# A change to a kernel

A Trainium2 kernel in raw Bass. Each change is traced through the code before it is run; then its result is given, and at the end why.

## The reference

~~~python
import numpy as np
import jax
import jax.numpy as jnp
def _softmax(x, axis=-1):
    return jax.nn.softmax(x, axis=axis)
def _gelu(x):
    return jax.nn.gelu(x, approximate=True)
def _silu(x):
    return jax.nn.silu(x)
def _sigmoid(x):
    return jax.nn.sigmoid(x)
def _layernorm(x, axis=-1, eps=1e-05):
    m = jnp.mean(x, axis=axis, keepdims=True)
    v = jnp.var(x, axis=axis, keepdims=True)
    return (x - m) / jnp.sqrt(v + eps)
def _scatter_add(tgt, idx, src, axis=0):
    return tgt.at[idx].add(src)
def _segment_sum(src, seg, n):
    return jax.ops.segment_sum(src, seg, n)
kernel_name = 'mk_cond_resid_d2_seqx_r4_fd4b69'
def setup_inputs(seed: int=0):
    np.random.seed(seed)
    _w = jnp.asarray
    def _rec_inputs():
        import jax
        import jax.numpy as jnp
        _rk = jax.random.key(seed)
        x = -0.000125 + 0.9999 * jax.random.normal(jax.random.fold_in(_rk, 1), (4, 512, 256), jnp.float32)
        _lenS = 512 - jax.random.randint(jax.random.fold_in(_rk, 7), (4,), 0, max(1, 512 // 4) + 1, jnp.int32)
        _lenS2 = 512 - jax.random.randint(jax.random.fold_in(_rk, 8), (4,), 0, max(1, 512 // 4) + 1, jnp.int32)
        cond_1024 = 0.00513981 + 1.0024 * jax.random.normal(jax.random.fold_in(_rk, 11), (4, 256), jnp.float32)
        return (x, cond_1024)
    x, cond_1024 = _rec_inputs()
    def _L0_cond_setup():
        import jax, jax.numpy as jnp
        import numpy as np
        IN_FEATURES = 256
        OUT_FEATURES = 256
        BATCH = 32
        SEQ = 256
        EPS = 1e-08
        key = jax.random.key(seed)
        k1, k2, k3 = jax.random.split(key, 3)
        Efou = jax.random.normal(k1, (BATCH, SEQ, IN_FEATURES), dtype=jnp.float32)
        y = jax.random.normal(k2, (BATCH, IN_FEATURES), dtype=jnp.float32)
        weight = jax.random.normal(k3, (IN_FEATURES, OUT_FEATURES), dtype=jnp.float32)
        return {'Efou': Efou, 'y': y, 'weight': weight}
    _L0_cond_all = _L0_cond_setup()
    _L0_cond_in = {k: v for k, v in _L0_cond_all.items() if k in ('weight',)}
    del _L0_cond_all
    def _L1_cond_setup():
        import jax, jax.numpy as jnp
        import numpy as np
        N, T, D, H = (128, 128, 256, 256)
        key = jax.random.key(seed)
        k1, k2, k3, k4 = jax.random.split(key, 4)
        x = jax.random.normal(k1, (N, T, D), dtype=jnp.float32)
        h0 = jax.random.normal(k2, (N, H), dtype=jnp.float32)
        Wx = jax.random.normal(k3, (D, H), dtype=jnp.float32) / np.sqrt(D)
        Wh = jax.random.normal(k4, (H, H), dtype=jnp.float32) / np.sqrt(H)
        b = jnp.zeros((H,), dtype=jnp.float32)
        return {'x': x, 'h0': h0, 'Wx': Wx, 'Wh': Wh, 'b': b}
    _L1_cond_all = _L1_cond_setup()
    _L1_cond_in = {k: v for k, v in _L1_cond_all.items() if k in ('Wx', 'Wh', 'b')}
    del _L1_cond_all
    return {'x': x, 'cond_1024': cond_1024, 'L0_cond_weight': _L0_cond_in['weight'], 'L1_cond_Wx': _L1_cond_in['Wx'], 'L1_cond_Wh': _L1_cond_in['Wh'], 'L1_cond_b': _L1_cond_in['b']}
def reference(x, cond_1024, L0_cond_weight, L1_cond_Wx, L1_cond_Wh, L1_cond_b):
    import jax
    import jax.numpy as jnp
    def _L0_cond_ref(Efou, y, weight):
        import jax, jax.numpy as jnp
        import numpy as np
        IN_FEATURES = 256
        OUT_FEATURES = 256
        BATCH = 32
        SEQ = 256
        EPS = 1e-08
        scale = 1.0 / np.sqrt(np.float32(weight.shape[0]))
        ys = y * scale
        d = jax.lax.rsqrt(jnp.einsum('bi,io->bo', ys * ys, weight * weight) + EPS)
        out = jnp.einsum('bsi,io->bso', Efou * ys[:, None, :], weight) * d[:, None, :]
        return out
    def _L1_cond_ref(x, h0, Wx, Wh, b):
        import jax, jax.numpy as jnp
        import numpy as np
        N, T, D, H = (128, 128, 256, 256)
        xp = jnp.einsum('ntd,dh->nth', x, Wx) + b
        def step(prev_h, xp_t):
            next_h = jnp.tanh(xp_t + prev_h @ Wh)
            return (next_h, next_h)
        _, hs = jax.lax.scan(step, h0, jnp.swapaxes(xp, 0, 1))
        return jnp.swapaxes(hs, 0, 1)
    x = x + _L0_cond_ref(x, cond_1024, L0_cond_weight)
    x = x + _L1_cond_ref(x, cond_1024, L1_cond_Wx, L1_cond_Wh, L1_cond_b)
    return x
_drawn_inputs = setup_inputs
def setup_inputs(seed=0):
    import zlib
    import numpy as np
    out = dict(_drawn_inputs(seed))
    spreads = {'L1_cond_b': (0.0, 0.1)}
    factors = {}
    for name, (base, spread) in spreads.items():
        noise = np.random.default_rng([zlib.crc32(name.encode()), seed]).standard_normal(out[name].shape)
        drawn = base * np.exp(spread * noise) if base else spread * noise
        out[name] = jnp.asarray(drawn.astype(out[name].dtype))
    for name, factor in factors.items():
        out[name] = (out[name] * factor).astype(out[name].dtype)
    return out
~~~

## The kernel

This version passes the check below.

~~~python
from contextlib import ExitStack
import concourse.bass as bass
from concourse import mybir
F32 = mybir.dt.float32
BF16 = mybir.dt.bfloat16
ALU = mybir.AluOpType
ACT = mybir.ActivationFunctionType
P = 128
Q = 32
QUADS = P // Q
BANK = 512
EPS = 1e-8
DMA = 16
WINDOW = 7
FILL_EVEN, FILL_ODD, FILL_PIECE, FILL_TRANSPOSES = 640, 352, 32, 96
X_TRANSPOSE = 0
X_COPY = 1
LINEAR = (4, 6, 8, 10)
OUT_TRANSPOSE = 14
OUT_COPY, OUT_FREE = 15, 30
INPUT = (16, 18, 20, 22)
SEED_TAIL = (1, 2)
SEED_HEAD = (27, 28)
def build_cond_residual_rnn(nc, x, cond, w0, wx, wh, bias, out):
    B, T, D = x.shape
    HALVES = D // P
    L = P // B
    BLOCKS = T // L
    HL = L // 2
    PAD = (WINDOW - 1) * B
    SLOTS = L // 2
    assert HALVES == 2 and D == HALVES * P and T == BLOCKS * L and L % 4 == 0 and BLOCKS >= 4
    assert SEED_HEAD[0] // 2 + 1 - (WINDOW - 1) >= SLOTS // 2
    ctx = ExitStack()
    with ctx:
        def sb(name, shape, dtype=F32):
            return ctx.enter_context(nc.sbuf_tensor(name, shape, dtype))
        def bank(name):
            return ctx.enter_context(nc.psum_tensor(name, [P, BANK], F32))
        def sem(name):
            return ctx.enter_context(nc.semaphore(name))
        w0_sb = sb("w0_sb", [P, HALVES, D])
        wx_sb = sb("wx_sb", [P, HALVES, D])
        wh_sb = sb("wh_sb", [P, HALVES, D])
        w0_sq = sb("w0_sq", [P, HALVES, D])
        bias_rows = sb("bias_rows", [HALVES, P])
        bias_t = sb("bias_t", [P, HALVES])
        ident = sb("ident", [P, P])
        zeros = sb("zeros", [P, BANK], BF16)
        cond_rows = sb("cond_rows", [B, D])
        ys = sb("ys", [P, HALVES, B])
        ys_sq = sb("ys_sq", [P, HALVES, B])
        energy = sb("energy", [P, HALVES, B])
        minus_half = sb("minus_half", [P, HALVES, B])
        demod = sb("demod", [P, HALVES, B])
        tanh_probe = sb("tanh_probe", [1, 1])
        x_rows = sb("x_rows", [P, 2, D])
        x_t = sb("x_t", [P, HALVES, B, L])
        xs_t = sb("xs_t", [P, HALVES, B, L])
        lin_t = sb("lin_t", [P, HALVES, B, L])
        x2_next = sb("x2_next", [P, HALVES, B, L])
        x2_now = sb("x2_now", [P, HALVES, B, L])
        h_t = sb("h_t", [P, HALVES, PAD + L * B])
        sum_t = sb("sum_t", [P, HALVES, B, L])
        out_rows = sb("out_rows", [P, D])
        z = [[bank(f"z{half}_{parity}") for parity in ("even", "odd")] for half in range(HALVES)]
        rows_ps = bank("rows_ps")
        lin_ps = bank("lin_ps")
        input_ps = bank("input_ps")
        idle_ps = bank("idle_ps")
        xt_ps, out_ps = rows_ps[:, 0:D], rows_ps[:, D:2 * D]
        cond_ps = lin_ps[:, 0:HALVES * B]
        bias_ps = lin_ps[:, HALVES * B:HALVES * (B + 1)]
        energy_ps = input_ps[:, 0:HALVES * B]
        cond_loaded = sem("cond_loaded")
        w0_loaded = sem("w0_loaded")
        wx_loaded = sem("wx_loaded")
        wh_loaded = sem("wh_loaded")
        bias_loaded = sem("bias_loaded")
        x_first_loaded = sem("x_first_loaded")
        x_loaded = sem("x_loaded")
        zeros_set = sem("zeros_set")
        h_padded = sem("h_padded")
        ident_zeroed = sem("ident_zeroed")
        ident_ready = sem("ident_ready")
        minus_half_set = sem("minus_half_set")
        tanh_loaded = sem("tanh_loaded")
        cond_transposed = sem("cond_transposed")
        bias_ready = sem("bias_ready")
        ys_ready = sem("ys_ready")
        ys_sq_ready = sem("ys_sq_ready")
        w0_sq_ready = sem("w0_sq_ready")
        energy_summed = sem("energy_summed")
        energy_ready = sem("energy_ready")
        demod_ready = sem("demod_ready")
        z_opened = sem("z_opened")
        z_ready = [sem("z0_ready"), sem("z1_ready")]
        h_ready = [sem("h0_ready"), sem("h1_ready")]
        z_seeded = sem("z_seeded")
        x_transposed = sem("x_transposed")
        x_t_ready = sem("x_t_ready")
        xs_ready = sem("xs_ready")
        lin_summed = sem("lin_summed")
        lin_ready = sem("lin_ready")
        x2_ready = sem("x2_ready")
        x2_kept = sem("x2_kept")
        input_summed = sem("input_summed")
        sum_ready = sem("sum_ready")
        out_transposed = sem("out_transposed")
        out_rows_ready = sem("out_rows_ready")
        out_stored = sem("out_stored")
        assert X_TRANSPOSE < LINEAR[0] and LINEAR[-1] < OUT_TRANSPOSE < INPUT[0] and INPUT[-1] < SEED_HEAD[0]
        def blocks(engine, block):
            block(0, True, False)
            with nc.Fori(1, BLOCKS - 1, engines=(engine.engine,), hint_back_edge=True) as i:
                block(i, False, False)
            block(BLOCKS - 1, False, True)
        def token_rows(dram, t0):
            return dram[:, bass.ds(t0, L), :]
        def split_rows(w):
            return w.rearrange("(k p) n -> p k n", p=P)
        block_ctx = ctx.enter_context(nc.Block())
        @block_ctx.sync
        def _(sp):
            sp.dma_start(cond_rows[:], cond).then_inc(cond_loaded, DMA)
            sp.dma_start(x_rows[:, 1, :], token_rows(x, 0)).then_inc(x_first_loaded, DMA)
            sp.dma_start(bias_rows[:], bias.rearrange("(h p) -> h p", p=P)).then_inc(bias_loaded, DMA)
            sp.dma_start(x_rows[:, 0, :], token_rows(x, L)).then_inc(x_loaded, DMA)
            def load(i):
                sp.wait_ge(x_transposed, i + 2)
                sp.dma_start(x_rows[:, 0, :], token_rows(x, (i + 2) * L)).then_inc(x_loaded, DMA)
            def store(i):
                sp.wait_ge(out_rows_ready, i + 1)
                sp.dma_start(token_rows(out, i * L), out_rows[:]).then_inc(out_stored, DMA)
            load(0)
            with sp.Fori(1, BLOCKS - 2) as i:
                load(i)
                store(i - 1)
            for i in range(BLOCKS - 3, BLOCKS):
                store(i)
            sp.wait_ge(out_stored, DMA * BLOCKS)
        @block_ctx.gpsimd
        def _(pool):
            nc.gpsimd.memset(ident[:], 0.0).then_inc(ident_zeroed, 1)
            nc.gpsimd.memset(minus_half[:], -0.5).then_inc(minus_half_set, 1)
            pool.wait_ge(ident_zeroed, 1)
            nc.gpsimd.affine_select(out=ident[:], in_=ident[:], compare_op=ALU.not_equal, fill=1.0,
                                    base=0, pattern=[[-1, P]], channel_multiplier=1).then_inc(ident_ready, 1)
            nc.gpsimd.memset(h_t[:, :, 0:PAD], 0.0).then_inc(h_padded, 1)
            nc.gpsimd.memset(h_t[:, :, (L - 1) * B:PAD + (L - 1) * B], 0.0).then_inc(h_padded, 1)
            pool.dma_start(wh_sb[:], split_rows(wh)).then_inc(wh_loaded, DMA)
            pool.wait_ge(minus_half_set, 1)
            pool.wait_ge(energy_ready, 1)
            nc.gpsimd.tensor_tensor(demod[:], energy[:], minus_half[:], ALU.pow).then_inc(demod_ready, 1)
        @block_ctx.tensor
        def _(pe):
            def stream_zeros(columns):
                while columns > 0:
                    n = min(columns, BANK)
                    nc.tensor.matmul(idle_ps[0:Q, 0:n], zeros[:, 0:Q], zeros[:, 0:n], start=True, stop=True,
                                     tile_position=(0, 0))
                    columns -= n
            def transpose_x(slot):
                for k in range(HALVES):
                    last = nc.tensor.transpose(xt_ps[:, k * P:(k + 1) * P], x_rows[:, slot, k * P:(k + 1) * P],
                                               ident[:])
                last.then_inc(x_transposed, 1)
            def transpose_out():
                for half in range(HALVES):
                    last = nc.tensor.transpose(out_ps[:, half * P:(half + 1) * P],
                                               sum_t[:, half].rearrange("p b t -> p (b t)"), ident[:])
                last.then_inc(out_transposed, 1)
            def by_tiles(dst, weights, half, moving, **flags):
                for q in range(QUADS):
                    at = half * P + Q * q
                    last = nc.tensor.matmul(dst[Q * q:Q * (q + 1), :], weights[:, at:at + Q], moving,
                                            tile_position=(0, Q * q), **flags)
                return last
            PIECES = [(half, k) for half in range(HALVES) for k in range(HALVES)]
            def piece_of_product(dst, weights, tokens, half, k):
                return by_tiles(dst[:, half * P:(half + 1) * P], weights[:, k], half,
                                tokens[:, k].rearrange("p b t -> p (b t)"), start=(k == 0), stop=(k == HALVES - 1))
            def whole_product(dst, weights, tokens):
                for half, k in PIECES:
                    last = piece_of_product(dst, weights, tokens, half, k)
                return last
            pe.wait_ge(zeros_set, 1)
            for half in range(HALVES):
                for parity in range(2):
                    for q in range(QUADS):
                        last = nc.tensor.matmul(z[half][parity][Q * q:Q * (q + 1), 0:PAD + SLOTS * B], zeros[:, 0:Q],
                                                zeros[:, 0:PAD + SLOTS * B], start=True, stop=True,
                                                tile_position=(0, Q * q))
            last.then_inc(z_opened, 1)
            stream_zeros(1280)
            pe.wait_ge(ident_ready, 1)
            pe.wait_ge(cond_loaded, DMA)
            for k in range(HALVES):
                last = nc.tensor.transpose(cond_ps[:, k * B:(k + 1) * B], cond_rows[:, k * P:(k + 1) * P],
                                           ident[0:B, 0:B])
            last.then_inc(cond_transposed, 1)
            stream_zeros(1408)
            pe.wait_ge(x_first_loaded, DMA)
            transpose_x(1)
            stream_zeros(640)
            pe.wait_ge(ys_sq_ready, 1)
            pe.wait_ge(w0_sq_ready, 1)
            for half in range(HALVES):
                for k in range(HALVES):
                    last = by_tiles(energy_ps[:, half * B:(half + 1) * B], w0_sq[:, k], half, ys_sq[:, k],
                                    start=(k == 0), stop=(k == HALVES - 1))
            last.then_inc(energy_summed, 1)
            pe.wait_ge(bias_loaded, DMA)
            nc.tensor.transpose(bias_ps, bias_rows[:], ident[0:HALVES, 0:HALVES]).then_inc(cond_transposed, 1)
            stream_zeros(512)
            pe.wait_ge(bias_ready, 1)
            pe.wait_ge(xs_ready, 1)
            whole_product(lin_ps, w0_sb, xs_t).then_inc(lin_summed, 1)
            stream_zeros(6144)
            pe.wait_ge(wx_loaded, DMA)
            pe.wait_ge(x2_ready, 1)
            whole_product(input_ps, wx_sb, x2_next).then_inc(input_summed, 1)
            pe.wait_ge(wh_loaded, DMA)
            pe.wait_ge(h_padded, 2)
            stream_zeros(1536)
            pe.wait_ge(z_seeded, 2)
            ORDERS = ([(0, 0), (0, 1), (1, 0), (1, 1)], [(0, 0), (1, 0), (0, 1), (1, 1)])
            def block(i, first, last_block):
                for s in range(L):
                    if s in (SEED_TAIL[0] + 1, SEED_TAIL[1] + 1):
                        pe.wait_ge(z_seeded, 4 * i + 3 + SEED_TAIL.index(s - 1))
                    if not last_block and s in (SEED_HEAD[0] + 1, SEED_HEAD[1] + 1):
                        pe.wait_ge(z_seeded, 4 * i + 5 + SEED_HEAD.index(s - 1))
                    h_end = PAD + B * ((s - 1) % L + 1)
                    z_end = PAD + B * (s // 2 + 1)
                    waited = set()
                    for k, half in ORDERS[s % 2]:
                        if k not in waited:
                            pe.wait_ge(h_ready[k], i * L + s + 1)
                            waited.add(k)
                        last = by_tiles(z[half][s % 2][:, z_end - WINDOW * B:z_end], wh_sb[:, k], half,
                                        h_t[:, k, h_end - WINDOW * B:h_end], start=False, stop=True,
                                        skip_group_check=True)
                        if k == HALVES - 1:
                            last.then_inc(z_ready[half], 1)
                    if last_block and s == L - 1:
                        continue
                    fill = FILL_EVEN if s % 2 == 0 else FILL_ODD
                    if not last_block:
                        if s == X_TRANSPOSE:
                            pe.wait_ge(x_loaded, DMA * (i + 1))
                            transpose_x(0)
                            fill = FILL_TRANSPOSES
                        if s == LINEAR[0]:
                            pe.wait_ge(xs_ready, i + 2)
                        if s == INPUT[0]:
                            pe.wait_ge(x2_ready, i + 2)
                        if s in LINEAR:
                            last = piece_of_product(lin_ps, w0_sb, xs_t, *PIECES[LINEAR.index(s)])
                            fill = FILL_PIECE
                        if s in INPUT:
                            last = piece_of_product(input_ps, wx_sb, x2_next, *PIECES[INPUT.index(s)])
                            fill = FILL_PIECE
                        if s == LINEAR[-1]:
                            last.then_inc(lin_summed, 1)
                        if s == INPUT[-1]:
                            last.then_inc(input_summed, 1)
                    if not first and s == OUT_TRANSPOSE:
                        pe.wait_ge(sum_ready, 2 * i)
                        transpose_out()
                        fill = FILL_TRANSPOSES
                    stream_zeros(fill)
            blocks(pe, block)
            pe.wait_ge(sum_ready, 2 * BLOCKS)
            transpose_out()
        @block_ctx.vector
        def _(dve):
            def cut(tile, lo, hi):
                return tile[:].rearrange("p h b t -> p (h b) t")[:, :, lo:hi]
            def per_column(tile):
                return tile[:].rearrange("p h (b o) -> p (h b) o", o=1).broadcast_to([P, HALVES * B, L])
            def scale_x(n):
                dve.wait_ge(x_t_ready, n)
                nc.vector.tensor_tensor(cut(xs_t, 0, L), cut(x_t, 0, L), per_column(ys), ALU.mult)\
                    .then_inc(xs_ready, 1)
            def make_x2(n):
                dve.wait_ge(lin_summed, n)
                product = lin_ps[:, 0:D].rearrange("p (c t) -> p c t", t=L)
                nc.vector.tensor_tensor(cut(lin_t, 0, L), product, per_column(demod), ALU.mult).then_inc(lin_ready, 1)
                dve.wait_ge(lin_ready, n)
                nc.vector.tensor_tensor(cut(x2_next, 0, L), cut(lin_t, 0, L), cut(x_t, 0, L), ALU.add)\
                    .then_inc(x2_ready, 1)
            def keep_x2(lo, hi):
                nc.vector.tensor_copy(cut(x2_now, lo, hi), cut(x2_next, lo, hi)).then_inc(x2_kept, 1)
            def add_out(lo, hi):
                for half in range(HALVES):
                    h = h_t[:, half, PAD + B * lo:PAD + B * hi].rearrange("p (t b) -> p b t", b=B)
                    last = nc.vector.tensor_tensor(sum_t[:, half, :, lo:hi], x2_now[:, half, :, lo:hi], h, ALU.add)
                last.then_inc(sum_ready, 1)
            def seed(parity, lo, hi):
                for half in range(HALVES):
                    src = input_ps[:, half * P:(half + 1) * P].rearrange("p (b u v) -> p v u b", b=B, v=2)
                    dst = z[half][parity][:, PAD + B * lo // 2:PAD + B * hi // 2].rearrange("p (u b) -> p u b", b=B)
                    last = nc.vector.tensor_scalar(dst, src[:, parity, lo // 2:hi // 2], bias_t[:, half:half + 1],
                                                   None, ALU.add)
                last.then_inc(z_seeded, 1)
            def states_written(count):
                for ready in h_ready:
                    dve.wait_ge(ready, count)
            nc.vector.memset(zeros[:], 0.0).then_inc(zeros_set, 1)
            dve.wait_ge(cond_transposed, 1)
            nc.vector.tensor_scalar(ys[:].rearrange("p h b -> p (h b)"), cond_ps, float(D) ** -0.5,
                                    None, ALU.mult).then_inc(ys_ready, 1)
            dve.wait_ge(ys_ready, 1)
            nc.vector.tensor_tensor(ys_sq[:], ys[:], ys[:], ALU.mult).then_inc(ys_sq_ready, 1)
            for half in range(HALVES):
                nc.vector.tensor_copy(h_t[:, half, PAD + B * (L - 1):PAD + B * L],
                                      cond_ps[:, half * B:(half + 1) * B]).then_inc(h_ready[half], 1)
            dve.wait_ge(w0_loaded, DMA)
            nc.vector.tensor_tensor(w0_sq[:], w0_sb[:], w0_sb[:], ALU.mult).then_inc(w0_sq_ready, 1)
            scale_x(1)
            dve.wait_ge(energy_summed, 1)
            nc.vector.tensor_scalar(energy[:].rearrange("p h b -> p (h b)"), energy_ps, EPS, None,
                                    ALU.add).then_inc(energy_ready, 1)
            dve.wait_ge(cond_transposed, 2)
            nc.vector.tensor_copy(bias_t[:], bias_ps).then_inc(bias_ready, 1)
            dve.wait_ge(demod_ready, 1)
            make_x2(1)
            dve.wait_ge(x2_ready, 1)
            keep_x2(0, HL)
            keep_x2(HL, L)
            dve.wait_ge(z_opened, 1)
            dve.wait_ge(input_summed, 1)
            dve.wait_ge(bias_ready, 1)
            for parity in range(2):
                seed(parity, 0, HL)
            def block(i, first, last_block):
                if not first:
                    states_written(i * L + 1)
                    dve.wait_ge(x2_kept, 2 * i + 1)
                    add_out(HL, L)
                for parity, s in enumerate(SEED_TAIL):
                    states_written(i * L + s + 1)
                    seed(parity, HL, L)
                if not first:
                    dve.wait_ge(sum_ready, 2 * i)
                    keep_x2(HL, L)
                if not last_block:
                    scale_x(i + 2)
                    dve.wait_ge(x2_kept, 2 * i + 2)
                    make_x2(i + 2)
                states_written(i * L + HL + 1)
                if not first:
                    dve.wait_ge(out_transposed, i)
                add_out(0, HL)
                if not last_block:
                    dve.wait_ge(x2_ready, i + 2)
                    dve.wait_ge(sum_ready, 2 * i + 1)
                    keep_x2(0, HL)
                    dve.wait_ge(input_summed, i + 2)
                    for parity, s in enumerate(SEED_HEAD):
                        states_written(i * L + s + 1)
                        seed(parity, 0, HL)
            blocks(dve, block)
            states_written(T + 1)
            dve.wait_ge(x2_kept, 2 * BLOCKS)
            add_out(HL, L)
        @block_ctx.scalar
        def _(act):
            act.dma_start(w0_sb[:], split_rows(w0)).then_inc(w0_loaded, DMA)
            act.dma_start(wx_sb[:], split_rows(wx)).then_inc(wx_loaded, DMA)
            act.wait_ge(minus_half_set, 1)
            nc.scalar.activation(tanh_probe[:], minus_half[0:1, 0, 0:1], ACT.Tanh).then_inc(tanh_loaded, 1)
            def copy_x(n):
                act.wait_ge(x_transposed, n)
                nc.scalar.copy(x_t[:].rearrange("p h b t -> p (h b t)"), xt_ps).then_inc(x_t_ready, 1)
            def copy_out(n):
                act.wait_ge(out_transposed, n)
                nc.scalar.copy(out_rows[:], out_ps).then_inc(out_rows_ready, 1)
            copy_x(1)
            def block(i, first, last_block):
                for s in range(L):
                    h_at, z_at = PAD + B * s, PAD + B * (s // 2)
                    for half in range(HALVES):
                        act.wait_ge(z_ready[half], i * L + s + 1)
                        nc.scalar.activation(h_t[:, half, h_at:h_at + B], z[half][s % 2][:, z_at:z_at + B],
                                             ACT.Tanh).then_inc(h_ready[half], 1)
                    if not last_block and s == X_COPY:
                        copy_x(i + 2)
                    if not first and s == OUT_COPY:
                        copy_out(i)
                    if not first and s == OUT_FREE:
                        act.wait_ge(out_stored, DMA * i)
            blocks(act, block)
            copy_out(BLOCKS)
_INS = ["x", "cond_1024", "L0_cond_weight", "L1_cond_Wx", "L1_cond_Wh", "L1_cond_b"]
_OUTS = [((4, 512, 256), "float32")]
def kernel(**inputs):
    import numpy as _np
    import concourse.bacc as _bacc
    from concourse import mybir as _mybir
    from concourse.bass_utils import run_bass_kernel_spmd as _run
    nc = _bacc.Bacc("TRN2", target_bir_lowering=False, num_devices=1)
    arrays, args = {}, []
    for name in _INS:
        a = _np.ascontiguousarray(inputs[name])
        arrays[f"in_{name}_dram"] = a
        args.append(nc.dram_tensor(f"in_{name}_dram", a.shape, _mybir.dt.from_np(a.dtype), kind="ExternalInput").ap())
    for i, (shape, dtype) in enumerate(_OUTS):
        dt = _mybir.dt.from_np(_np.dtype(dtype))
        args.append(nc.dram_tensor(f"out_{i}_dram", shape, dt, kind="ExternalOutput").ap())
    build_cond_residual_rnn(nc, *args)
    r = _run(nc, [arrays], core_ids=[0])
    return r.results[0]["out_0_dram"]
~~~

## The check

Each version is built for the chip and then run in the instruction-level simulator with its race detector on. The run must end, and the outputs must be finite and agree with the reference within bounds. A version can fail by a data race, a semaphore race, a deadlock, NaN or inf, wrong values, a read of memory that it has not written, or a refusal by the build. The simulator fills memory that was never written with NaN and refuses most reads of bytes that still belong to an earlier tile. The race detector takes semaphore waits and drains, with what follows from them, as order. Queue order serves between TensorE's matmuls and transposes, except in the row-tile case below; on another engine it does not order a compute instruction's write after an earlier compute instruction's read, whatever the distance. It also counts as data races, when nothing orders them, two engines on one PSUM bank and 32-partition quadrant, reads included; two matmuls from different row tiles of one tiling mode into one bank and quadrant; and two Pool instructions in which different Q7 cores both read or both write the same 16 partitions, the cores being counted from each operand's start partition. A wait on an engine's compute instruction covers its earlier compute instructions. Most reads of SBUF or PSUM bytes last written under another tensor's name are refused, padding included.

## Change 1, to the kernel above

~~~diff
--- before.py
+++ after.py
@@ -12,7 +12,7 @@
 EPS = 1e-8
 DMA = 16
 WINDOW = 7
-FILL_EVEN, FILL_ODD, FILL_PIECE, FILL_TRANSPOSES = 640, 352, 32, 96
+FILL_EVEN, FILL_ODD, FILL_TRANSPOSES = 672, 352, 96
 X_TRANSPOSE = 0
 X_COPY = 1
 LINEAR = (4, 6, 8, 10)
@@ -43,7 +43,6 @@
         wx_sb = sb("wx_sb", [P, HALVES, D])
         wh_sb = sb("wh_sb", [P, HALVES, D])
         w0_sq = sb("w0_sq", [P, HALVES, D])
-        bias_rows = sb("bias_rows", [HALVES, P])
         bias_t = sb("bias_t", [P, HALVES])
         ident = sb("ident", [P, P])
         zeros = sb("zeros", [P, BANK], BF16)
@@ -69,8 +68,8 @@
         input_ps = bank("input_ps")
         idle_ps = bank("idle_ps")
         xt_ps, out_ps = rows_ps[:, 0:D], rows_ps[:, D:2 * D]
+        last_ps = [out_ps, lin_ps]
         cond_ps = lin_ps[:, 0:HALVES * B]
-        bias_ps = lin_ps[:, HALVES * B:HALVES * (B + 1)]
         energy_ps = input_ps[:, 0:HALVES * B]
         cond_loaded = sem("cond_loaded")
         w0_loaded = sem("w0_loaded")
@@ -86,7 +85,6 @@
         minus_half_set = sem("minus_half_set")
         tanh_loaded = sem("tanh_loaded")
         cond_transposed = sem("cond_transposed")
-        bias_ready = sem("bias_ready")
         ys_ready = sem("ys_ready")
         ys_sq_ready = sem("ys_sq_ready")
         w0_sq_ready = sem("w0_sq_ready")
@@ -124,7 +122,7 @@
         def _(sp):
             sp.dma_start(cond_rows[:], cond).then_inc(cond_loaded, DMA)
             sp.dma_start(x_rows[:, 1, :], token_rows(x, 0)).then_inc(x_first_loaded, DMA)
-            sp.dma_start(bias_rows[:], bias.rearrange("(h p) -> h p", p=P)).then_inc(bias_loaded, DMA)
+            sp.dma_start(bias_t[:], bias.rearrange("(h p) -> p h", p=P), allow_slow_non_contiguous=True).then_inc(bias_loaded, DMA)
             sp.dma_start(x_rows[:, 0, :], token_rows(x, L)).then_inc(x_loaded, DMA)
             def load(i):
                 sp.wait_ge(x_transposed, i + 2)
@@ -136,8 +134,10 @@
             with sp.Fori(1, BLOCKS - 2) as i:
                 load(i)
                 store(i - 1)
-            for i in range(BLOCKS - 3, BLOCKS):
-                store(i)
+            store(BLOCKS - 3)
+            store(BLOCKS - 2)
+            sp.wait_ge(out_rows_ready, BLOCKS + 1)
+            sp.dma_start(token_rows(out, (BLOCKS - 1) * L), out_rows[:]).then_inc(out_stored, DMA)
             sp.wait_ge(out_stored, DMA * BLOCKS)
         @block_ctx.gpsimd
         def _(pool):
@@ -165,10 +165,12 @@
                     last = nc.tensor.transpose(xt_ps[:, k * P:(k + 1) * P], x_rows[:, slot, k * P:(k + 1) * P],
                                                ident[:])
                 last.then_inc(x_transposed, 1)
+            def transpose_half(dst, half):
+                return nc.tensor.transpose(dst[:, half * P:(half + 1) * P],
+                                           sum_t[:, half].rearrange("p b t -> p (b t)"), ident[:])
             def transpose_out():
                 for half in range(HALVES):
-                    last = nc.tensor.transpose(out_ps[:, half * P:(half + 1) * P],
-                                               sum_t[:, half].rearrange("p b t -> p (b t)"), ident[:])
+                    last = transpose_half(out_ps, half)
                 last.then_inc(out_transposed, 1)
             def by_tiles(dst, weights, half, moving, **flags):
                 for q in range(QUADS):
@@ -180,9 +182,11 @@
             def piece_of_product(dst, weights, tokens, half, k):
                 return by_tiles(dst[:, half * P:(half + 1) * P], weights[:, k], half,
                                 tokens[:, k].rearrange("p b t -> p (b t)"), start=(k == 0), stop=(k == HALVES - 1))
-            def whole_product(dst, weights, tokens):
-                for half, k in PIECES:
-                    last = piece_of_product(dst, weights, tokens, half, k)
+            def half_products(dst, weights, tokens, k):
+                for half in range(HALVES):
+                    last = nc.tensor.matmul(dst[:, half * P:(half + 1) * P], weights[:, k, half * P:(half + 1) * P],
+                                            tokens[:, k].rearrange("p b t -> p (b t)"),
+                                            start=(k == 0), stop=(k == HALVES - 1), skip_group_check=True)
                 return last
             pe.wait_ge(zeros_set, 1)
             for half in range(HALVES):
@@ -202,7 +206,6 @@
             stream_zeros(1408)
             pe.wait_ge(x_first_loaded, DMA)
             transpose_x(1)
-            stream_zeros(640)
             pe.wait_ge(ys_sq_ready, 1)
             pe.wait_ge(w0_sq_ready, 1)
             for half in range(HALVES):
@@ -210,23 +213,24 @@
                     last = by_tiles(energy_ps[:, half * B:(half + 1) * B], w0_sq[:, k], half, ys_sq[:, k],
                                     start=(k == 0), stop=(k == HALVES - 1))
             last.then_inc(energy_summed, 1)
-            pe.wait_ge(bias_loaded, DMA)
-            nc.tensor.transpose(bias_ps, bias_rows[:], ident[0:HALVES, 0:HALVES]).then_inc(cond_transposed, 1)
-            stream_zeros(512)
-            pe.wait_ge(bias_ready, 1)
             pe.wait_ge(xs_ready, 1)
-            whole_product(lin_ps, w0_sb, xs_t).then_inc(lin_summed, 1)
-            stream_zeros(6144)
+            for k in range(HALVES):
+                last = half_products(lin_ps, w0_sb, xs_t, k)
+            last.then_inc(lin_summed, 1)
+            stream_zeros(1536)
             pe.wait_ge(wx_loaded, DMA)
-            pe.wait_ge(x2_ready, 1)
-            whole_product(input_ps, wx_sb, x2_next).then_inc(input_summed, 1)
+            for k in range(HALVES):
+                pe.wait_ge(x2_ready, k + 1)
+                last = half_products(input_ps, wx_sb, x2_next, k)
+            last.then_inc(input_summed, 1)
             pe.wait_ge(wh_loaded, DMA)
             pe.wait_ge(h_padded, 2)
-            stream_zeros(1536)
-            pe.wait_ge(z_seeded, 2)
+            stream_zeros(1024)
             ORDERS = ([(0, 0), (0, 1), (1, 0), (1, 1)], [(0, 0), (1, 0), (0, 1), (1, 1)])
             def block(i, first, last_block):
                 for s in range(L):
+                    if first and s < 2:
+                        pe.wait_ge(z_seeded, s + 1)
                     if s in (SEED_TAIL[0] + 1, SEED_TAIL[1] + 1):
                         pe.wait_ge(z_seeded, 4 * i + 3 + SEED_TAIL.index(s - 1))
                     if not last_block and s in (SEED_HEAD[0] + 1, SEED_HEAD[1] + 1):
@@ -254,13 +258,13 @@
                         if s == LINEAR[0]:
                             pe.wait_ge(xs_ready, i + 2)
                         if s == INPUT[0]:
-                            pe.wait_ge(x2_ready, i + 2)
+                            pe.wait_ge(x2_ready, 2 * (i + 2))
                         if s in LINEAR:
                             last = piece_of_product(lin_ps, w0_sb, xs_t, *PIECES[LINEAR.index(s)])
-                            fill = FILL_PIECE
+                            fill = 0
                         if s in INPUT:
                             last = piece_of_product(input_ps, wx_sb, x2_next, *PIECES[INPUT.index(s)])
-                            fill = FILL_PIECE
+                            fill = 0
                         if s == LINEAR[-1]:
                             last.then_inc(lin_summed, 1)
                         if s == INPUT[-1]:
@@ -271,8 +275,9 @@
                         fill = FILL_TRANSPOSES
                     stream_zeros(fill)
             blocks(pe, block)
-            pe.wait_ge(sum_ready, 2 * BLOCKS)
-            transpose_out()
+            for half in range(HALVES):
+                pe.wait_ge(sum_ready, 2 * BLOCKS + half)
+                transpose_half(last_ps[half], half).then_inc(out_transposed, 1)
         @block_ctx.vector
         def _(dve):
             def cut(tile, lo, hi):
@@ -285,17 +290,22 @@
                     .then_inc(xs_ready, 1)
             def make_x2(n):
                 dve.wait_ge(lin_summed, n)
-                product = lin_ps[:, 0:D].rearrange("p (c t) -> p c t", t=L)
-                nc.vector.tensor_tensor(cut(lin_t, 0, L), product, per_column(demod), ALU.mult).then_inc(lin_ready, 1)
-                dve.wait_ge(lin_ready, n)
-                nc.vector.tensor_tensor(cut(x2_next, 0, L), cut(lin_t, 0, L), cut(x_t, 0, L), ALU.add)\
-                    .then_inc(x2_ready, 1)
+                for half in range(HALVES):
+                    product = lin_ps[:, half * P:(half + 1) * P].rearrange("p (b t) -> p b t", t=L)
+                    scale = demod[:, half].rearrange("p (b o) -> p b o", o=1).broadcast_to([P, B, L])
+                    nc.vector.tensor_tensor(lin_t[:, half], product, scale, ALU.mult).then_inc(lin_ready, 1)
+                for half in range(HALVES):
+                    dve.wait_ge(lin_ready, 2 * n - 1 + half)
+                    nc.vector.tensor_tensor(x2_next[:, half], lin_t[:, half], x_t[:, half], ALU.add)\
+                        .then_inc(x2_ready, 1)
             def keep_x2(lo, hi):
                 nc.vector.tensor_copy(cut(x2_now, lo, hi), cut(x2_next, lo, hi)).then_inc(x2_kept, 1)
+            def add_half(half, lo, hi):
+                h = h_t[:, half, PAD + B * lo:PAD + B * hi].rearrange("p (t b) -> p b t", b=B)
+                return nc.vector.tensor_tensor(sum_t[:, half, :, lo:hi], x2_now[:, half, :, lo:hi], h, ALU.add)
             def add_out(lo, hi):
                 for half in range(HALVES):
-                    h = h_t[:, half, PAD + B * lo:PAD + B * hi].rearrange("p (t b) -> p b t", b=B)
-                    last = nc.vector.tensor_tensor(sum_t[:, half, :, lo:hi], x2_now[:, half, :, lo:hi], h, ALU.add)
+                    last = add_half(half, lo, hi)
                 last.then_inc(sum_ready, 1)
             def seed(parity, lo, hi):
                 for half in range(HALVES):
@@ -322,16 +332,14 @@
             dve.wait_ge(energy_summed, 1)
             nc.vector.tensor_scalar(energy[:].rearrange("p h b -> p (h b)"), energy_ps, EPS, None,
                                     ALU.add).then_inc(energy_ready, 1)
-            dve.wait_ge(cond_transposed, 2)
-            nc.vector.tensor_copy(bias_t[:], bias_ps).then_inc(bias_ready, 1)
             dve.wait_ge(demod_ready, 1)
             make_x2(1)
-            dve.wait_ge(x2_ready, 1)
+            dve.wait_ge(x2_ready, 2)
             keep_x2(0, HL)
             keep_x2(HL, L)
             dve.wait_ge(z_opened, 1)
             dve.wait_ge(input_summed, 1)
-            dve.wait_ge(bias_ready, 1)
+            dve.wait_ge(bias_loaded, DMA)
             for parity in range(2):
                 seed(parity, 0, HL)
             def block(i, first, last_block):
@@ -354,7 +362,7 @@
                     dve.wait_ge(out_transposed, i)
                 add_out(0, HL)
                 if not last_block:
-                    dve.wait_ge(x2_ready, i + 2)
+                    dve.wait_ge(x2_ready, 2 * (i + 2))
                     dve.wait_ge(sum_ready, 2 * i + 1)
                     keep_x2(0, HL)
                     dve.wait_ge(input_summed, i + 2)
@@ -362,9 +370,12 @@
                         states_written(i * L + s + 1)
                         seed(parity, 0, HL)
             blocks(dve, block)
-            states_written(T + 1)
             dve.wait_ge(x2_kept, 2 * BLOCKS)
-            add_out(HL, L)
+            for half in range(HALVES):
+                dve.wait_ge(h_ready[half], T + 1)
+                add_half(half, HL, L).then_inc(sum_ready, 1)
+            dve.wait_ge(out_transposed, BLOCKS)
+            nc.vector.tensor_copy(out_rows[:, 0:P], last_ps[0][:, 0:P]).then_inc(out_rows_ready, 1)
         @block_ctx.scalar
         def _(act):
             act.dma_start(w0_sb[:], split_rows(w0)).then_inc(w0_loaded, DMA)
@@ -392,7 +403,8 @@
                     if not first and s == OUT_FREE:
                         act.wait_ge(out_stored, DMA * i)
             blocks(act, block)
-            copy_out(BLOCKS)
+            act.wait_ge(out_transposed, BLOCKS + 1)
+            nc.scalar.copy(out_rows[:, P:D], last_ps[1][:, P:D]).then_inc(out_rows_ready, 1)
 _INS = ["x", "cond_1024", "L0_cond_weight", "L1_cond_Wx", "L1_cond_Wh", "L1_cond_b"]
 _OUTS = [((4, 512, 256), "float32")]
 def kernel(**inputs):
~~~

### Trace

1. The diff, hunk by hunk.
- Constants: `FILL_PIECE` goes and `FILL_EVEN` becomes 672. This touches the `idle_ps` filler only.
- Buffers and names: `bias_rows`, `bias_ps` and `bias_ready` go; `last_ps = [out_ps, lin_ps]` is new (banks `rows_ps` and `lin_ps`).
- SP: bias is loaded straight into `bias_t` [128, 2]; the last store waits `out_rows_ready` 17.
- PE helpers: `transpose_half` is split out; `whole_product` becomes `half_products`, untiled, one k for both halves.
- PE prologue: the bias transpose and some filler go; the products run k-outer into `lin_ps` and `input_ps`; `x2_ready` waits are 1 and 2.
- PE block: `z_seeded` waits at s = 0 and 1 of the first block; `x2_ready` target 2(i+2); fills of 0.
- PE tail: two half transposes into two banks.
- DVE: `make_x2` works by halves; `add_half` is added; the bias copy goes; the tail adds by halves and copies half of `out_rows`.
- ACT tail: copies the other half of `out_rows`.

2. Bias. The DMA writes `bias_t[p, h]` from `bias[h*128+p]`, partition in dim 0, and the only readers are the `seed` calls. The first one follows `dve.wait_ge(bias_loaded, DMA)`. All 256 elements are written before any read. No use of `bias_ready`, `bias_rows` or `cond_transposed` 2 remains in the printed code. The handling of `allow_slow_non_contiguous=True` lies in the builder, whose lines are left out. Closed as to data.

3. Prologue product into `lin_ps`. Can DVE still be reading `cond_ps` in that bank? PE waits `xs_ready` 1, incremented by `scale_x(1)`, which follows the `ys` operation and both `h_t` copies on DVE. A wait on it covers them. The operands `w0_sb` (w0_loaded, waited by DVE before `w0_sq`) and `xs_t` are written. Full-array matmuls and earlier column-tiled ones all start at row tile 0, so there is no row-tile conflict. No race here.

4. The written-bits for the same product. Is each sum complete? With D = 256, B = 4, L = 32, the issue order is:
- k=0, half 0: `lin_ps[:, 0:128]`, start=True, stop=False.
- k=0, half 1: `lin_ps[:, 128:256]`, start=True, stop=False.
- k=1, half 0: `lin_ps[:, 0:128]`, start=False, stop=True.
- k=1, half 1: `lin_ps[:, 128:256]`, start=False, stop=True.

The Trainium skill's PSUM page states that a first_mm matmul clears the written-bits of the entire 2 KiB bank on each quadrant it writes, and that a later matmul without it overwrites where the bit is clear. The second matmul writes all four quadrants of the same bank, so it clears the bits of columns 0:128, then sets only 128:256. The third matmul finds clear bits and replaces the k=0 partial sum. The fourth finds its bits set and accumulates properly.

The old order, half outer and k inner, closed half 0 before half 1 started, so it was safe. `skip_group_check=True` lets the interleaved groups through the group check. Thus half 0 of the first block's linear product holds only the k=1 contribution: a finite wrong value.

5. The same test on `input_ps`: two k=0 starts in one bank, then k=1. The half 0 product loses its k=0 part again, so the seeds of z for half 0 of tokens 0..31 are wrong as well. Earlier bits from `energy_ps` do not help, since the second start clears the bank. In-block `piece_of_product` follows PIECES (0,0),(0,1),(1,0),(1,1) and is sound.

6. Does the loss reach the output? `make_x2(1)` multiplies `lin_ps[:, 0:128]` by `demod`, adds `x_t`, and `keep_x2` copies the result to `x2_now`, which `add_half` adds to h. `demod` normalises each linear output to about unit size over 256 inputs; dropping 128 of them leaves an error of the order of 0.7 on x's first 128 features for 32 tokens in every batch. Hidden states in block 0 are also disturbed. Nothing recomputes block 0.

7. `make_x2` counts. `lin_ready` goes 1,2 for n=1 (waits 1,2), and 3,4 for n=2 (waits 3,4); for n=16 waits are 31,32. `x2_ready` totals 2n; PE at block i waits 2(i+2), i.e. 4 at i=0, 32 at i=14. The rewrite of `lin_t` for n follows a DVE wait on `x2_ready` 2(n-1), which covers its earlier readers. `x2_next` is rewritten after `x2_kept` 2i+2 and after `input_summed`. `x2_ready` 1 covers half 0 and 2 covers half 1 for the k-split input product. Closed.

8. First-block seeds. At s=0 PE waits `z_seeded` 1 and writes the even banks while DVE may seed the odd banks: distinct banks. At s=1 it waits 2. ACT reads even z only after `z_ready` 1, odd after 2. `copy_x(2)` follows `z_ready` 2, which follows both seeds and so `make_x2(1)`'s reads of `x_t`. The fill of 672 splits into 512 and 160; a fill of 0 issues nothing. Closed.

9. Tail counts, BLOCKS = 16. `sum_ready` reaches 1 + 2*15 = 31 after the blocks, then 32 and 33; PE waits 32 and 33. `out_transposed` reaches 15, then 16 and 17; DVE waits 16, ACT waits 17. `out_rows_ready` reaches 15, then 17; SP waits 17.

Can DVE overwrite `out_rows` while store 14 reads it? DVE waits `h_ready` 513, whose last increment ACT issues after its `out_stored` 240 wait at s=30. Ordered. The DVE copy reads `rows_ps` while PE writes `lin_ps`, and ACT reads `lin_ps` only after count 17. The halves of `sum_t` and `out_rows` are disjoint. Closed.

10. Weighing. No race, missing wait or stuck count was found; the tail's two-engine write of `out_rows` is ordered. The certain fault, on every schedule, is step 4: interleaved start flags in one PSUM bank drop the k=0 half of the half 0 sums in the prologue, first in `lin_ps` and then in `input_ps`. The forecast is a run that ends with finite outputs, visibly wrong in the first 32 tokens.

Verdict before the run: it gives wrong values (chance of passing: 4 in 100).

### Result

The version gave wrong values.

~~~text
output 0 (4, 512, 256): relative error 1.083e-01 (under 2e-2 is asked for); farthest at (1, 13, 25): -3.3276257514953613 for 1.0819156169891357
~~~

## Trying a fix

Steps 4 and 5 found this fault, and step 6 its reach: the message's place (1, 13, 25) is token 13, inside block 0, and feature 25, inside half 0. A repair must leave one start per bank in `half_products`, keeping the k-outer order that `x2_ready` needs.

~~~diff
--- before.py
+++ after.py
@@ -187,5 +187,5 @@
                     last = nc.tensor.matmul(dst[:, half * P:(half + 1) * P], weights[:, k, half * P:(half + 1) * P],
                                             tokens[:, k].rearrange("p b t -> p (b t)"),
-                                            start=(k == 0), stop=(k == HALVES - 1), skip_group_check=True)
+                                            start=(k == 0 and half == 0), stop=(k == HALVES - 1), skip_group_check=True)
                 return last
             pe.wait_ge(zeros_set, 1)
~~~

The start on half 0 clears the bits of the whole bank in all four quadrants, so half 1's first matmul overwrites columns 128:256, stale or never written, and both k=1 matmuls accumulate. This mends `lin_ps` and `input_ps` alike. Counts, waits and issue order stay the same. The remaining risk is a second wrong value that the large error hid; the first run named no race, so a pass is likely. Chance of passing: 95 in 100.

The patched version passed the check.

The run confirms the patch, though not on a chip. It cures the fault and adds no order; it gives up nothing of the change and keeps `skip_group_check=True`. Before the patch, "must leave one start per bank" and "the k-outer order that `x2_ready` needs" are too strong: half-outer order, as in `PIECES`, works with two starts, and half 0 can still wait for `x2_ready` 1, then 2.

## Why change 1 failed

The rule is from the Trainium skill's PSUM page: on trn2 a start clears the written-bits, not the data, of the whole 2 KiB bank on each quadrant it writes, and a matmul without one overwrites where the bit is clear. Before the change `PIECES` completed half 0 before half 1 started. A chip would be harmed too: the page reports the overwriting as measured, with no error raised.

The trace in hindsight. The forecast was right. Step 4 decided it, by writing out the four matmuls and applying the bank-wide clear; step 5 repeated this for `input_ps`, and step 6 carried the loss to the output.

Step 5 names only half 0's seeds; half 1's are wrong too, since its k=0 product reads the damaged `x2_next[:, 0]`. In step 10 the tail's write of `out_rows` is ordered against the stores; the two engines' copies are not ordered with each other, and are safe because they write the disjoint halves and read the two different banks, `rows_ps` and `lin_ps`, that step 9 names.

Step 2 left `allow_slow_non_contiguous=True` open as a builder matter, and step 4 inferred what `skip_group_check=True` does from its name. The patched version keeps both and passes, so the bias load is settled for this check.

To carry over. When a change leaves two accumulation groups open together in one PSUM bank and quadrant, write out the start flags in issue order. On trn2 a second start in that bank and quadrant makes the first group's next matmul without a start overwrite its partial sum.
